# A change to a kernel

A Trainium2 kernel in raw Bass for eight cores. Each change is traced through the code before it is run; then its result is given, and at the end why.

## The inputs

From the reference program:

~~~python
kernel_name = 'mk_sandwich_d1_jaxref_1024_50769d'
def setup_inputs(seed: int = 0):
    np.random.seed(seed)
    _w = jnp.asarray
    def _L0_attn_setup():
        import jax, jax.numpy as jnp
        import numpy as np
        DIM = 1024
        HEADS = 16
        HEAD_DIM = DIM // HEADS
        SCALE = HEAD_DIM ** (-0.5)
        key = jax.random.key(seed)
        ks = jax.random.split(key, 6)
        B, N = (2, 2048)
        s = DIM ** (-0.5)
        return {'x': jax.random.normal(ks[0], (B, N, DIM), dtype=jnp.float32), 'Wq': jax.random.normal(ks[1], (DIM, DIM), dtype=jnp.float32) * s, 'Wk': jax.random.normal(ks[2], (DIM, DIM), dtype=jnp.float32) * s, 'Wv': jax.random.normal(ks[3], (DIM, DIM), dtype=jnp.float32) * s, 'Wo': jax.random.normal(ks[4], (DIM, DIM), dtype=jnp.float32) * s, 'bo': jnp.zeros((DIM,), dtype=jnp.float32)}
    _L0_attn_in = _L0_attn_setup()
    def _L0_ffn_setup():
        import jax, jax.numpy as jnp
        import numpy as np
        D_IN, D_HID = (1024, 4096)
        def _ternary(key, shape):
            return jax.random.randint(key, shape, -1, 2).astype(jnp.float32)
        def _tlin(x, w, s):
            return jnp.einsum('bsi,oi->bso', x, w) * s
        key = jax.random.key(seed)
        ks = jax.random.split(key, 12)
        inv = lambda fan: 1.0 / np.sqrt(fan).astype(np.float32)
        return {'x': jax.random.normal(ks[0], (4, 2048, D_IN), dtype=jnp.float32), 'w1_w': _ternary(ks[1], (D_HID, D_IN)), 'w1_s': jax.random.uniform(ks[2], (D_HID,), dtype=jnp.float32) * inv(D_IN), 'w2_w': _ternary(ks[3], (D_HID, D_IN)), 'w2_s': jax.random.uniform(ks[4], (D_HID,), dtype=jnp.float32) * inv(D_IN), 'h1_w': _ternary(ks[5], (D_HID, D_HID)), 'h1_s': jax.random.uniform(ks[6], (D_HID,), dtype=jnp.float32) * inv(D_HID), 'h2_w': _ternary(ks[7], (D_HID, D_HID)), 'h2_s': jax.random.uniform(ks[8], (D_HID,), dtype=jnp.float32) * inv(D_HID), 'w3_w': _ternary(ks[9], (D_IN, D_HID)), 'w3_s': jax.random.uniform(ks[10], (D_IN,), dtype=jnp.float32) * inv(D_HID)}
    _L0_ffn_in = _L0_ffn_setup()
    _d = {
        "L0_attn_x": _L0_attn_in["x"],
        "L0_attn_Wq": _L0_attn_in["Wq"],
        "L0_attn_Wk": _L0_attn_in["Wk"],
        "L0_attn_Wv": _L0_attn_in["Wv"],
        "L0_attn_Wo": _L0_attn_in["Wo"],
        "L0_attn_bo": _L0_attn_in["bo"],
        "L0_ffn_w1_w": _L0_ffn_in["w1_w"],
        "L0_ffn_w1_s": _L0_ffn_in["w1_s"],
        "L0_ffn_w2_w": _L0_ffn_in["w2_w"],
        "L0_ffn_w2_s": _L0_ffn_in["w2_s"],
        "L0_ffn_h1_w": _L0_ffn_in["h1_w"],
        "L0_ffn_h1_s": _L0_ffn_in["h1_s"],
        "L0_ffn_h2_w": _L0_ffn_in["h2_w"],
        "L0_ffn_h2_s": _L0_ffn_in["h2_s"],
        "L0_ffn_w3_w": _L0_ffn_in["w3_w"],
        "L0_ffn_w3_s": _L0_ffn_in["w3_s"],
    }
    _x0 = _d["L0_attn_x"]
    _d["L0_attn_x"] = jax.random.normal(jax.random.fold_in(jax.random.key(seed), 1), (8, 4096, 1024), dtype=_x0.dtype)
    del _x0
    return _d
~~~

## The kernel

This version passes the check below. Parts that the changes do not touch are left out, as marked.

~~~python
import numpy as np
import contextlib
import concourse.bass as bass
import concourse.mybir as mybir
from concourse.bass_utils import run_bass_kernel_spmd
F32 = mybir.dt.float32
BF16 = mybir.dt.bfloat16
AF = mybir.ActivationFunctionType
ALU = mybir.AluOpType
AX = mybir.AxisListType.X
D = 1024
DC = 8
HID = 4096
HC = 32
NP = 8
NG = 8
# ... lines 17 to 37 left out
    what, _ = step_kind(i)
# ... lines 39 to 44 left out
STEP_NO = {ki: n for n, ki in enumerate(STEPS)}
def w_index(i):
    what, n = step_kind(i)
# ... lines 48 to 68 left out
BACK_OF = {n if what == "conv" else w_index(STEPS[n][1]): m
           for m, (what, n) in enumerate(RING) if BACK[m]}
# ... lines 71 to 78 left out
def slots(k, i):
    if k < NG:
        return [k * 128 + s for s in range(slots_until(i - 1), slots_until(i))]
    if k == NG and i < 2:
        return [NG * 128 + i]
# ... lines 84 to 104 stand in the diff
    dram = lambda n, sh, dt=F32, kind="ExternalInput": nc.dram_tensor(n, sh, dt, kind=kind).ap()
    xS = dram("xS", [NG, 128, DC * 512])
    wvH = dram("wvH", [2, 128, DC * 512])
    wkq = dram("wkq", [NP, 128, 2 * DC * 128])
    woF = dram("woF", [DC, 128, D])
# ... lines 110 to 114 left out
    outT = dram("outT", [D, S], kind="ExternalOutput")
    wB = dram("wB", [WIDX, 128, 2048], BF16, kind="Internal")
    woB = dram("woB", [4, 128, 2048], BF16, kind="Internal")
    kD = dram("kD", [NP, 128, S], BF16, kind="Internal")
    qD = dram("qD", [NP, 128, S], BF16, kind="Internal")
    vD = dram("vD", [NP, 128, S], BF16, kind="Internal")
# ... lines 121 to 123 left out
    with ctx:
        sb = lambda n, sh, dt=F32: ctx.enter_context(nc.sbuf_tensor(n, sh, dt))
        sem = lambda n: ctx.enter_context(nc.semaphore(n))
        ones_b = sb("ones_b", [128, 128], BF16)
        ones_f = sb("ones_f", [128, 128], F32)
# ... lines 129 to 132 left out
        bo_sb = sb("bo_sb", [128, DC], F32)
        bo_c = sb("bo_c", [128, DC], F32)
        bsum = sb("bsum", [128, 2], F32)
        w1s_sb = sb("w1s_sb", [128, HC], F32)
        w2s_sb = sb("w2s_sb", [128, HC], F32)
# ... lines 138 to 140 left out
        w1h = sb("w1h", [128, HC], F32)
        w12h = sb("w12h", [128, HC], F32)
        negM = sb("negM", [128, NP * NG], F32)
# ... lines 144 to 150 left out
        kT = [sb(f"kT{i}", [128, S], BF16) for i in range(2)]
        vT = [sb(f"vT{i}", [128, S], BF16) for i in range(2)]
        qT = [sb(f"qT{i}", [128, 512], BF16) for i in range(2)]
# ... lines 154 to 158 left out
        att = [sb(f"att{i}", [128, 512], BF16) for i in range(NP)]
        lnb = sb("lnb", [128, 6 * 512], F32)
        LN = lambda i: lnb[:, 512 * i:512 * (i + 1)]
        psum = ctx.enter_context(nc.psum_tensor("psum", [128, 4096], F32))
        PB = lambda b: psum[:, 512 * b:512 * (b + 1)]
        actx = contextlib.ExitStack()
        sa = lambda n, sh, dt=F32: actx.enter_context(nc.sbuf_tensor(n, sh, dt))
        xn = sa("xn", [128, DC * S], BF16)
        XN = lambda c, a, b: xn[:, a // 512 * 4096 + c * 512 + a % 512:][:, 0:b - a]
        wvS = [sa(f"wvS{i}", [128, DC * 512], BF16) for i in range(2)]
# ... lines 169 to 176 stand in the diff
        hB = sf("hB", [128, HC * 512], BF16)
        gB = sf("gB", [128, HC * 512], BF16)
# ... lines 179 to 185 left out
        d_const = sem("d_const")
        d_x = [sem(f"d_x{i}") for i in range(NG)]
        d_wv = [sem(f"d_wv{i}") for i in range(2)]
        d_wkq = [sem(f"d_wkq{i}") for i in range(2)]
        d_wof = sem("d_wof"); d_wos = sem("d_wos")
# ... lines 191 to 197 stand in the diff
        d_wcb = [sem(f"d_wcb{i}") for i in range(NRING)]
        d_ml = sem("d_ml")
# ... lines 200 to 203 left out
        v_set = sem("v_set"); v_cst = sem("v_cst"); t_bo = sem("t_bo"); v_bo = sem("v_bo")
        s_sq = sem("s_sq"); t_st = sem("t_st"); v_m = sem("v_m"); v_t1 = sem("v_t1")
# ... lines 206 to 212 stand in the diff
        t_sc = sem("t_sc"); s_exp = sem("s_exp"); t_pv = sem("t_pv"); v_acc = sem("v_acc")
        v_f2 = sem("v_f2"); v_f3 = sem("v_f3"); t_rs = sem("t_rs")
# ... lines 215 to 225 left out
        def fw(k, i):
            return STEP_NO[(k, i)] + 1
# ... lines 228 to 235 stand in the diff
                if count["bd"]:
# ... lines 237 to 242 stand in the diff
                    t.wait_ge(v_var, s - 1)
                t.wait_ge(d_x[s], 16)
                for c in range(DC):
                    x = XN(c, s * 512, s * 512 + 512)
                    t.matmul(PB(b), ones_b[:, :], x, start=(c == 0), stop=(c == DC - 1))
                    t.wait_ge(s_sq, s * DC + c + 1)
                    o = (s * DC + c) % 12 * 512
                    t.matmul(PB(b + 1), ones_b[:, :], pT[:, o:o + 512],
                             start=(c == 0), stop=(c == DC - 1)).then_inc(t_st, 1)
            def v_step(n):
                z, h, ch = PROJ_NO[("v", n)], n // 16, n % 16 * 2
                t.wait_ge(d_wv[h], 16)
                if n < 16:
                    t.wait_ge(v_xn, DC * (ch // 4 + 1))
                for e in range(2):
                    if z > 0:
                        t.wait_ge(s_ev, 2 * z - 1 + e)
                    for c in range(DC):
                        m = t.matmul(PB(5 + e), XN(c, (ch + e) * 128, (ch + e) * 128 + 128),
# ... lines 262 to 264 left out
            def kq_step(n):
                z, p, s = PROJ_NO[("kq", n)], n // 8, n % 8
                t.wait_ge(d_wkq[p % 2], 16 * (p // 2 + 1))
                for e in range(2):
                    if z > 0:
                        t.wait_ge(s_ev, 2 * z - 1 + e)
                    for c in range(DC):
                        o = (e * DC + c) * 128
                        m = t.matmul(PB(5 + e), wkqS[p % 2][:, o:o + 128],
                                     XN(c, s * 512, s * 512 + 512),
# ... lines 275 to 286 stand in the diff
            def bound(p):
                t.wait_ge(v_dg, 4 * (p + 1))
                bank7_free()
                t.matmul(psum[:, 3584:3616], ones_f[:, :], dg[:, :], start=True, stop=True,
                         skip_group_check=True).then_inc(t_bd, 1)
                count["bd"] += 1
            def pv(g):
                n, c = g // 16, g % 16
# ... lines 295 to 300 stand in the diff
                    first, last = c == 0 and j == 0, c == 15 and j == 1
                    t.matmul(psum[0:64, 2048:2560], v[:, kc:kc + 64], pT[:, o:o + 512],
                             start=first, stop=last, skip_group_check=True, tile_position=(0, 0))
                    m = t.matmul(psum[64:128, 2048:2560], v[:, kc + 64:kc + 128],
                                 pT[:, o + 512:o + 1024],
                                 start=first, stop=last, skip_group_check=True, tile_position=(0, 64))
                m.then_inc(t_pv, 1)
            def attention(g):
                n, c = g // 16, g % 16
                if c == 1 and n > 0:
                    t.wait_ge(v_f3, n)
                    bank7_free()
                    for i, part in enumerate((accH, accL)):
                        t.matmul(psum[0:64, 3584:4096], ones_b[:, 0:64], part[:, 0:512],
                                 start=(i == 0), stop=(i == 1), skip_group_check=True,
                                 tile_position=(0, 0))
                        m = t.matmul(psum[64:128, 3584:4096], ones_b[:, 0:64], part[:, 512:1024],
                                     start=(i == 0), stop=(i == 1), skip_group_check=True,
                                     tile_position=(0, 64))
# ... lines 320 to 327 stand in the diff
                        kc = (2 * c + j) * 128
                        t.matmul(PB(2 * j), kT[n % 2][0:64, kc:kc + 128], qT[n % 2][0:64, :],
                                 start=True, stop=True, skip_group_check=True, tile_position=(0, 0))
                        t.matmul(PB(2 * j + 1), kT[n % 2][64:128, kc:kc + 128], qT[n % 2][64:128, :],
                                 start=True, stop=True, skip_group_check=True,
# ... lines 333 to 335 left out
                elif c == 2:
                    pv(g - 2)
# ... lines 338 to 370 stand in the diff
                    else:
                        kq_step(n)
                for n in NORM.get(a, []):
# ... lines 374 to 379 stand in the diff
                wr = ring[m % NRING]
                W = lambda c: wr[:, c * 128:(c + 1) * 128]
                t.wait_ge((d_wc if CAST[m] else d_wr)[m % NRING], 16 * loads(m))
                g = k - 1
                if what == "w3":
# ... lines 385 to 390 left out
                    if half == 0:
                        if j == 2 or j >= 5 or (k == NG + 1 and j > 2):
                            t.wait_ge(s_o, 8 * gg + j - 1)
                        elif j in (3, 4):
                            t.wait_ge(v_pj, 8 * g + 4 + j)
                    for c in range(16):
                        mm = t.matmul(PB(5 + j % 2), W(c), H(16 * half + c),
                                      start=(half == 0 and c == 0), stop=(half == 1 and c == 15),
                                      skip_group_check=True)
                    mm.then_inc(t_fw, 1)
                elif what == "wo":
                    for e in range(2):
# ... lines 403 to 405 left out
                        if j < 2:
                            if k == 1:
                                t.wait_ge(s_ev, 2 * len(PROJ))
# ... lines 409 to 412 left out
                        for c in range(DC):
                            mm = t.matmul(PB(6 - j % 2), W(e * DC + c), att[c][:],
                                          start=(c == 0), stop=(c == DC - 1), skip_group_check=True)
                        mm.then_inc(t_wo if e == 0 else t_fw, 1)
                elif what == "w12":
# ... lines 418 to 423 left out
                    for c in range(DC):
                        if n == 0:
                            t.wait_ge(v_l2, 8 * g + c + 1)
                        mm = t.matmul(PB(5), W(c), ln2b[c][:], start=(c == 0), stop=(c == DC - 1),
                                      skip_group_check=True)
# ... lines 429 to 435 left out
                else:
# ... lines 437 to 450 left out
                    for c in range(16):
                        mm = t.matmul(PB(5 + j % 2), W(c), src(16 * half + c),
                                      start=(half == 0 and c == 0), stop=(half == 1 and c == 15),
                                      skip_group_check=True)
# ... lines 455 to 462 left out
            def result_sums(gg):
# ... lines 464 to 466 left out
                else:
                    t.wait_ge(v_v2, NG)
                    t.wait_ge(s_fl, NP * NG)
# ... lines 470 to 503 left out
        def scalar(s):
# ... lines 505 to 510 left out
            def squares(i):
                s.wait_ge(d_x[i], 16)
                for c in range(DC):
# ... lines 514 to 517 left out
                    s.activation(out=pT[:, o:o + 512], in_=XN(c, i * 512, i * 512 + 512),
                                 func=AF.Square).then_inc(s_sq, 1)
# ... lines 520 to 525 left out
            def v_step(n):
                z = PROJ_NO[("v", n)]
                if n >= 2:
                    s.wait_ge(d_vst[n % 2], 16 * (n // 2))
                dst = vt[n % 2].rearrange("p (r c o) -> p r c o", c=2, o=128)
                for e in range(2):
                    s.wait_ge(t_ev, 2 * z + 1 + e)
                    s.activation(out=dst[:, :, e, :],
                                 in_=PB(5 + e).rearrange("p (r o) -> p r o", o=128),
                                 func=AF.Copy).then_inc(s_ev, 1)
# ... lines 536 to 547 stand in the diff
                s.activation(out=bnd2[:], in_=bnd2[:], func=AF.Ln, bias=epsT[:, 0:1]).then_inc(s_bl, 1)
                s.wait_ge(s_bl, p + 1)
                s.activation(out=bnd2[:], in_=bnd2[:], func=AF.Exp, scale=0.5).then_inc(s_bx, 1)
            def attention(g):
                n, c = g // 16, g % 16
                if c == 1 and n > 0:
# ... lines 554 to 557 left out
                    s.activation(out=recT[:], in_=PB(7), func=AF.Ln).then_inc(s_fl, 1)
                    s.wait_ge(s_fl, n)
                    s.activation(out=recT[:], in_=recT[:], func=AF.Exp, scale=-1.0).then_inc(s_rec, 1)
                if n < NP * NG:
                    if now[0] == GELU:
                        use(EXPLN)
                    if c == 0 and n < NP:
                        s.wait_ge(v_neg, n + 1)
                    col = (n % 8) * NG + n // 8
                    for j in range(2):
# ... lines 568 to 572 left out
                        s.activation(out=pT[:, o:o + 1024], in_=psum[:, j * 1024:(j + 1) * 1024],
# ... lines 574 to 580 left out
            for i in range(8):
                if i + 2 < 8:
                    squares(i + 2)
                if i + 1 < 8:
                    rstd(i + 1)
# ... lines 586 to 597 stand in the diff
                    else:
                        kq_step(n)
                if a in BOUND:
                    bound(BOUND[a])
            def step(k, i):
                what, n = step_kind(i)
                g = k - 1
                if what == "w3" and n % 2 == 1:
                    j = n // 2
                    s.wait_ge(t_fw, fw(k, i))
                    s.activation(out=G1(j), in_=PB(5 + j % 2), func=AF.Copy,
                                 scale=w3s_sb[:, j:j + 1])
                    s.activation(out=G1(8 + j), in_=PB(5 + j % 2), func=AF.Square,
                                 scale=w3s_sb[:, j:j + 1]).then_inc(s_o, 1)
                elif what == "wo":
                    for e in range(2):
                        j = 2 * n + e
                        s.wait_ge(v_pj, 8 * g + j + 1)
                        s.activation(out=G1(24 + j), in_=G1(16 + j), func=AF.Square).then_inc(s_psq, 1)
                elif what == "w12":
# ... lines 618 to 623 left out
                    s.activation(out=TM(4 + n % 2), in_=PB(5), func=AF.Tanh,
                                 scale=w1h[:, n:n + 1]).then_inc(s_th, 1)
# ... lines 626 to 642 left out
            for k in range(1, NG + 2):
                g = k - 1
                for i in range(NSTEP if k <= NG else 20):
                    if has_step(k, i):
                        step(k, i)
                    if k <= NG:
                        if i == 10:
# ... lines 650 to 653 left out
                            s.activation(out=LN(2), in_=PB(7), func=AF.Ln, scale=1.0 / D,
# ... lines 655 to 670 left out
                    if k <= NG:
                        if 11 <= i <= 14:
                            for j in (2 * (i - 11), 2 * (i - 11) + 1):
                                s.wait_ge(v_x2, 8 * g + j + 1)
                                s.activation(out=G1(24 + j), in_=TM(j),
                                             func=AF.Square).then_inc(s_xsq, 1)
                        gelus(k, i)
            result_rstd(NG - 1)
        def vector(v):
            v.memset(ones_b[:], 1.0).then_inc(v_set, 1)
            v.memset(ones_f[:], 1.0).then_inc(v_set, 1)
# ... lines 682 to 686 left out
            v.memset(selB[64:128, :], 1.0).then_inc(v_set, 1)
            for i in range(4):
# ... lines 689 to 706 stand in the diff
                if s >= 2:
                    v.wait_ge(d_m[s % 2], 16 * (s // 2))
                    v.wait_ge(v_u, DC * (s - 1))
                v.tensor_scalar(out=m, in0=PB(b), scalar1=1.0 / D, scalar2=None,
                                op0=ALU.mult).then_inc(v_m, 1)
                v.wait_ge(v_m, s + 1)
                v.tensor_tensor(out=rr, in0=m, in1=m, op=ALU.mult).then_inc(v_t1, 1)
                v.wait_ge(v_t1, s + 1)
                v.scalar_tensor_tensor(out=rr, in0=PB(b + 1), scalar=1.0 / D, in1=rr,
                                       op0=ALU.mult, op1=ALU.subtract).then_inc(v_var, 1)
            def normalise(s):
                m, rr = LN(s % 2), LN(2 + s % 2)
                v.wait_ge(s_rr, s + 1)
                if s > 0:
                    v.wait_ge(v_xn, DC * s)
                v.tensor_tensor(out=LN(4), in0=m, in1=rr, op=ALU.mult).then_inc(v_mr, 1)
                for c in range(DC):
# ... lines 724 to 726 left out
                    if n >= 2:
                        v.wait_ge(v_xn, n - 1)
                    v.tensor_tensor(out=u, in0=x, in1=rr, op=ALU.mult).then_inc(v_u, 1)
                    if c % 2 == 1:
                        for e in range(2):
                            x = XN(c - 1 + e, s * 512, s * 512 + 512)
                            u = LN(5) if e == 0 else recT[:]
                            if c == 1 and e == 0:
                                v.wait_ge(v_mr, s + 1)
# ... lines 736 to 757 stand in the diff
                    v.tensor_scalar(out=dg[:, 8 * i:8 * i + 8], in0=nrm[:, p % 2 * 8:p % 2 * 8 + 8],
                                    scalar1=quad[:, i:i + 1], scalar2=None,
                                    op0=ALU.mult).then_inc(v_dg, 1)
            def bound_2(p):
                v.wait_ge(t_bd, p + 1)
                if p > 0:
                    v.wait_ge(v_neg, p)
                v.tensor_reduce(out=kmax[:, 0:2],
                                in_=psum[:, 3584:3600].rearrange("p (h k) -> p h k", k=8),
                                axis=AX, op=ALU.max).then_inc(v_km, 1)
                v.wait_ge(v_km, p + 1)
                v.tensor_scalar(out=bnd[:], in0=psum[:, 3600:3608], scalar1=kmax[:, 0:1],
                                scalar2=None, op0=ALU.mult).then_inc(v_pa, 1)
                v.wait_ge(v_pa, p + 1)
                v.scalar_tensor_tensor(out=bnd2[:], in0=psum[:, 3608:3616], scalar=kmax[:, 1:2],
                                       in1=bnd[:], op0=ALU.mult, op1=ALU.max).then_inc(v_bd, 1)
            def bound_3(p):
                v.wait_ge(s_bx, p + 1)
                v.tensor_scalar(out=negM[:, p * NG:(p + 1) * NG], in0=bnd2[:], scalar1=-0.125,
                                scalar2=SHIFT, op0=ALU.mult, op1=ALU.add).then_inc(v_neg, 1)
            def wo_centre(c):
                w = lnb[:, 1024:2048]
                v.wait_ge(d_wof, 16 * (c + 1))
                if c > 0:
                    v.wait_ge(v_woc, c)
                v.tensor_reduce(out=wom[:, 0:1], in_=w, axis=AX, op=ALU.add).then_inc(v_wor, 1)
                v.wait_ge(v_wor, c + 1)
                v.tensor_scalar(out=wom[:, 1:2], in0=wom[:, 0:1], scalar1=1.0 / D, scalar2=None,
                                op0=ALU.mult).then_inc(v_wom, 1)
# ... lines 787 to 794 stand in the diff
            def add(g, j):
# ... lines 796 to 798 left out
                if c == 0:
                    if n > 0:
                        v.wait_ge(v_f3, n)
                    v.tensor_tensor(out=acc[:], in0=pT[:, o - 1024:o], in1=pT[:, o:o + 1024],
                                    op=ALU.add).then_inc(v_acc, 1)
                else:
                    v.wait_ge(v_acc, acc_no(g, j) - 1)
                    v.tensor_tensor(out=acc[:], in0=acc[:], in1=pT[:, o:o + 1024],
                                    op=ALU.add).then_inc(v_acc, 1)
            def second_half():
                if later[0] is not None:
                    g, later[0] = later[0], None
                    add(g, 1)
            def attention(g):
                n, c = g // 16, g % 16
                second_half()
                if c == 1 and n > 0:
                    v.wait_ge(s_rec, n)
                    if n > NP:
# ... lines 818 to 820 left out
                    v.tensor_tensor(out=att[(n - 1) % 8][:], in0=PB(4), in1=recT[:],
                                    op=ALU.mult).then_inc(v_att, 1)
                if n < NP * NG:
                    if c > 0:
                        add(g, 0)
                    later[0] = g
                if n < NP * NG and c == 15:
# ... lines 828 to 833 left out
                    v.tensor_tensor(out=accL[:], in0=acc[:], in1=accH[:],
                                    op=ALU.subtract).then_inc(v_f3, 1)
            variance(0)
            for s in range(8):
# ... lines 838 to 864 stand in the diff
                for n in NORM.get(a, []):
                    norm_max(n)
                if a + 1 in BOUND:
                    bound_1(BOUND[a + 1])
                if a in BOUND:
# ... lines 870 to 877 stand in the diff
                if what == "wo":
                    for e in range(2):
# ... lines 880 to 884 left out
                        v.tensor_scalar(out=G1(16 + j), in0=PB(6 - j % 2), scalar1=bo_c[:, j:j + 1],
                                        scalar2=None, op0=ALU.add).then_inc(v_pj, 1)
                elif what == "w12":
# ... lines 888 to 893 left out
                    v.scalar_tensor_tensor(out=TM(6 + n % 2), in0=TM(4 + n % 2), scalar=1.0,
                                           in1=PB(5), op0=ALU.add, op1=ALU.mult).then_inc(v_a, 1)
# ... lines 896 to 898 left out
                    v.scalar_tensor_tensor(out=H(n), in0=PB(6), scalar=w12h[:, n:n + 1],
                                           in1=TM(6 + n % 2), op0=ALU.mult,
                                           op1=ALU.mult).then_inc(v_h, 1)
                elif what in ("h1", "h2") and n % 2 == 1:
# ... lines 903 to 909 left out
                    v.tensor_scalar(out=TM(o % 4), in0=PB(5 + j % 2), scalar1=sc[:, j:j + 1],
                                    scalar2=None, op0=ALU.mult).then_inc(v_st, 1)
            def result_mean(gg):
                v.wait_ge(t_os1, gg + 1)
                v.wait_ge(v_l2, 8 * min(gg + 2, NG))
                v.tensor_scalar(out=LN(0), in0=PB(7), scalar1=1.0 / D, scalar2=None,
                                op0=ALU.mult).then_inc(v_m3, 1)
                v.wait_ge(v_m3, gg + 1)
                v.tensor_tensor(out=LN(1), in0=LN(0), in1=LN(0), op=ALU.mult).then_inc(v_t3, 1)
            def result_variance(gg):
                v.wait_ge(t_os2, gg + 1)
                v.wait_ge(v_t3, gg + 1)
                v.scalar_tensor_tensor(out=LN(2), in0=PB(7), scalar=1.0 / D, in1=LN(1),
                                       op0=ALU.mult, op1=ALU.subtract).then_inc(v_v3, 1)
            def result_mean_rstd(gg):
                v.wait_ge(s_rro, gg + 1)
                v.tensor_tensor(out=LN(3), in0=LN(0), in1=LN(2), op=ALU.mult).then_inc(v_mr3, 1)
            def result(gg, j):
# ... lines 928 to 931 left out
                v.tensor_tensor(out=u, in0=G1(j), in1=LN(2), op=ALU.mult).then_inc(v_r1, 1)
# ... lines 933 to 935 left out
                v.tensor_tensor(out=u, in0=u, in1=LN(3), op=ALU.subtract).then_inc(v_r2, 1)
                v.wait_ge(v_r2, n + 1)
                v.wait_ge(d_x2l[j % 2], 16 * (n // 2 + 1))
                v.tensor_tensor(out=x2l[j % 2][:], in0=u, in1=x2l[j % 2][:],
                                op=ALU.add).then_inc(v_res, 1)
            for k in range(1, NG + 2):
                g = k - 1
                for i in range(NSTEP if k <= NG else 20):
                    if has_step(k, i):
                        step(k, i)
                    if k <= NG:
                        if i == 10:
# ... lines 948 to 950 left out
                            v.tensor_tensor(out=LN(1), in0=LN(0), in1=LN(0),
                                            op=ALU.mult).then_inc(v_m2, 1)
                        if 11 <= i <= 14:
# ... lines 954 to 957 left out
                            for j in (2 * (i - 11), 2 * (i - 11) + 1):
                                if j >= 2:
                                    v.wait_ge(v_x2, 8 * g + j - 1)
                                v.tensor_tensor(out=LN(4 + j % 2), in0=G1(16 + j), in1=LN(2),
                                                op=ALU.mult).then_inc(v_u1, 1)
                            for j in (2 * (i - 11), 2 * (i - 11) + 1):
                                v.wait_ge(v_u1, 8 * g + j + 1)
                                v.wait_ge(d_xl[j // 4], 16 * (g + 1))
                                v.tensor_tensor(out=TM(j), in0=LN(4 + j % 2), in1=TM(j),
                                                op=ALU.add).then_inc(v_x2, 1)
                        if i == 16:
# ... lines 969 to 971 left out
                            v.scalar_tensor_tensor(out=LN(2), in0=PB(7), scalar=1.0 / D, in1=LN(1),
                                                   op0=ALU.mult, op1=ALU.subtract).then_inc(v_v2, 1)
# ... lines 974 to 976 left out
                            v.tensor_tensor(out=LN(3), in0=LN(0), in1=LN(2),
                                            op=ALU.mult).then_inc(v_mr2, 1)
                        if 16 <= i <= 19:
                            for j in (2 * (i - 16), 2 * (i - 16) + 1):
                                if j >= 2:
                                    v.wait_ge(v_l2, 8 * g + j - 1)
                                v.tensor_tensor(out=LN(4 + j % 2), in0=TM(j), in1=LN(2),
                                                op=ALU.mult).then_inc(v_u2, 1)
                            if i == 16:
                                v.wait_ge(v_mr2, g + 1)
                            for j in (2 * (i - 16), 2 * (i - 16) + 1):
                                v.wait_ge(v_u2, 8 * g + j + 1)
                                v.tensor_tensor(out=ln2b[j][:], in0=LN(4 + j % 2), in1=LN(3),
                                                op=ALU.subtract).then_inc(v_l2, 1)
# ... lines 991 to 1018 left out
        def gpsimd(e):
            def x_in(s):
                e.dma_start(out=xn[:, s * 4096:(s + 1) * 4096], in_=xS[s]).then_inc(d_x[s], 16)
            def wv_in(h):
                e.dma_start(out=wvS[h][:], in_=wvH[h]).then_inc(d_wv[h], 16)
            def wkq_in(p):
                if p >= 2:
# ... lines 1026 to 1037 stand in the diff
                e.dma_start(out=ring[m % NRING][:], in_=wF[RING[m][1]]).then_inc(d_wc[m % NRING], 16)
# ... lines 1039 to 1045 stand in the diff
                    convert_out(m - 2)
                if m < NPRE:
# ... lines 1048 to 1055 stand in the diff
                    m = NPRE + n
                    ring_free(e, m)
# ... lines 1058 to 1065 left out
            def result_out(gg, j):
                e.wait_ge(v_res, 8 * gg + j + 1)
                e.dma_start(out=outT[j * 128:(j + 1) * 128, gg * 512:(gg + 1) * 512],
                            in_=x2l[j % 2][:]).then_inc(d_os[j % 2], 16)
                if j + 2 < DC:
# ... lines 1071 to 1077 stand in the diff
                g = k - 1
                for i in range(NSTEP if k <= NG else 20):
# ... lines 1080 to 1110 left out
        def sync(y):
            for (dst, src) in [(bo_sb, bo_r), (w1s_sb, w1s), (w2s_sb, w2s), (h1s_sb, h1s),
                               (h2s_sb, h2s), (w3s_sb, w3s)]:
                y.dma_start(out=dst[:], in_=src).then_inc(d_const, 16)
            def v_store(n):
                h, ch = n // 16, n % 16 * 2
                y.wait_ge(s_ev, 2 * PROJ_NO[("v", n)] + 2)
                y.dma_start(out=vD[4 * h:4 * h + 4, :, ch * 128:ch * 128 + 256]
                            .rearrange("r p t -> p r t"),
                            in_=vt[n % 2].rearrange("p (r t) -> p r t", t=256)
                            ).then_inc(d_vst[n % 2], 16)
# ... lines 1122 to 1143 stand in the diff
                y.dma_start(out=lnb[:, 1024:2048], in_=woF[c]).then_inc(d_wof, 16)
            def wo_out(c):
                y.wait_ge(v_woc, c + 1)
                for st in range(4):
                    y.dma_start(out=woB[st].rearrange("p (e c o) -> p e c o", c=DC, o=128)[:, :, c, :],
                                in_=woc[:, st * 256:(st + 1) * 256].rearrange("p (e o) -> p e o", o=128)
                                ).then_inc(d_wos, 16)
            for s in range(8):
                y.wait_ge(v_m, s + 1)
                y.dma_start(out=mD[s], in_=LN(s % 2)).then_inc(d_m[s % 2], 16)
# ... lines 1154 to 1160 stand in the diff
            for a in range(16 * NP):
                for what, n in AFTER.get(a, []):
                    if what == "v":
                        v_store(n)
                    else:
# ... lines 1166 to 1176 stand in the diff
                    return
                m = NPRE + n
# ... lines 1179 to 1198 left out
            for k in range(1, NG + 2):
                for i in range(NSTEP if k <= NG else 20):
# ... lines 1201 to 1206 left out
                    for a in slots(k, i):
                        if a % 16 == 10 and a // 16 + 1 < NP * NG:
# ... lines 1209 to 1216 left out
def kernel(L0_attn_x, L0_attn_Wq, L0_attn_Wk, L0_attn_Wv, L0_attn_Wo, L0_attn_bo,
# ... lines 1218 to 1221 left out
    B, S, _ = x.shape
# ... lines 1223 to 1235 left out
        blocks(f(L0_ffn_h2_w), 2048)], axis=0)
# ... lines 1237 to 1258 left out
~~~

## The check

Each version is built for the chip and then run in the instruction-level simulator with its race detector on. The run must end, and the outputs must be finite and agree with the reference within bounds. A version can fail by a data race, a semaphore race, a deadlock, NaN or inf, wrong values, a read of memory that it has not written, or a refusal by the build. The simulator fills memory that was never written with NaN and refuses most reads of bytes that still belong to an earlier tile.

## Change 1, to the kernel above

~~~diff
--- before.py
+++ after.py
@@ -84,21 +84,22 @@
     return []
 PROJ = []
 for s in range(8):
-    PROJ += [("v", 2 * s), ("v", 2 * s + 1), ("kq", s), ("kq", 8 + s)]
-LATER = []
-for p in range(2, NP):
-    LATER += [("kq", 8 * p + s) for s in range(8)]
-    if p < 4:
-        LATER += [("v", 16 + 8 * (p - 2) + n) for n in range(8)]
-PROJ += LATER
+    PROJ += [("v", 2 * s), ("v", 2 * s + 1), ("kq", s)]
+AFTER = {}
+for n in range(8):
+    AFTER.setdefault(n * 10 // 8, []).append(("kq", 8 + n))
+MIDDLE = [("kq", 16 + s) for s in range(8)] + [("v", 16 + n) for n in range(4)] + \
+         [("kq", 24 + s) for s in range(8)] + [("v", 20 + n) for n in range(12)] + \
+         [("kq", 32 + s) for s in range(8)]
+for n, x in enumerate(MIDDLE):
+    AFTER.setdefault(10 + n * 48 // 40, []).append(x)
+for n in range(24):
+    AFTER.setdefault(58 + 2 * n, []).append(("kq", 40 + n))
+PROJ += [x for a in sorted(AFTER) for x in AFTER[a]]
 PROJ_NO = {x: n for n, x in enumerate(PROJ)}
-AFTER = {}
-for n, x in enumerate(LATER):
-    AFTER.setdefault(n * 57 // 40 if n < 40 else 57 + 2 * (n - 40), []).append(x)
-KQ = [n for what, n in PROJ if what == "kq"]
-KQ_NO = {n: o for o, n in enumerate(KQ)}
-NORM = {a + 1: [n for what, n in x if what == "kq"] for a, x in AFTER.items()}
-BOUND = {a + 3: n // 8 for a, x in AFTER.items() for what, n in x if what == "kq" and n % 8 == 7}
+KQ_NO = {n: n for n in range(64)}
+NORM = {a + 2: [n for what, n in x if what == "kq"] for a, x in AFTER.items()}
+BOUND = {a + 4: n // 8 for a, x in AFTER.items() for what, n in x if what == "kq" and n % 8 == 7}
 def build(S=4096):
     assert S == 512 * NG
     nc = bass.Bass("TRN2", target_bir_lowering=False)
@@ -169,8 +170,9 @@
         wkqS = [sa(f"wkqS{i}", [128, 2 * DC * 128], BF16) for i in range(2)]
         kqt = [sa(f"kqt{i}", [128, 512], BF16) for i in range(4)]
         vt = [sa(f"vt{i}", [128, 1024], BF16) for i in range(2)]
-        nsq = [sa(f"nsq{i}", [128, 512], BF16) for i in range(4)]
-        woc = vt[0]
+        nsqk = [sa(f"nsqk{i}", [128, 512], BF16) for i in range(3)]
+        nsqq = [sa(f"nsqq{i}", [128, 512], BF16) for i in range(3)]
+        woc = sa("woc", [128, 1024], BF16)
         actx.close()
         bctx = contextlib.ExitStack()
         sf = lambda n, sh, dt=F32: bctx.enter_context(nc.sbuf_tensor(n, sh, dt))
@@ -191,7 +193,8 @@
         d_kqs = [sem(f"d_kqs{i}") for i in range(4)]
         d_vst = [sem(f"d_vst{i}") for i in range(2)]
         d_m = [sem(f"d_m{i}") for i in range(2)]
-        d_kv = [sem(f"d_kv{i}") for i in range(2)]
+        d_kq = [sem(f"d_kq{i}") for i in range(2)]
+        d_v = [sem(f"d_v{i}") for i in range(2)]
         d_wr = [sem(f"d_wr{i}") for i in range(NRING)]
         d_wc = [sem(f"d_wc{i}") for i in range(NRING)]
         d_wb = [sem(f"d_wb{i}") for i in range(NRING)]
@@ -206,7 +209,7 @@
         v_var = sem("v_var"); s_ln = sem("s_ln"); s_rr = sem("s_rr"); v_mr = sem("v_mr")
         v_u = sem("v_u"); v_xn = sem("v_xn")
         t_ev = sem("t_ev"); s_ev = sem("s_ev")
-        v_nsq = sem("v_nsq"); t_nm = sem("t_nm"); v_nr = sem("v_nr"); v_dg = sem("v_dg")
+        v_nsq = sem("v_nsq"); s_nsq = sem("s_nsq"); t_nm = sem("t_nm"); v_nr = sem("v_nr"); v_dg = sem("v_dg")
         t_bd = sem("t_bd"); v_km = sem("v_km"); v_pa = sem("v_pa"); v_bd = sem("v_bd")
         s_bl = sem("s_bl"); s_bx = sem("s_bx"); v_neg = sem("v_neg")
         v_wor = sem("v_wor"); v_wom = sem("v_wom"); v_woc = sem("v_woc")
@@ -228,8 +231,14 @@
         def acc_no(g, j):
             n, c = g // 16, g % 16
             return 31 * n + (1 if c == 0 else 2 * c + j)
+        def kq_tile(n, e):
+            if n < 8 and e == 0:
+                return kT[0][:, n * 512:(n + 1) * 512]
+            if n == 0:
+                return qT[0][:]
+            return kqt[(2 * n + e) % 4][:]
         def tensor(t):
-            count = {"nm": 0, "bd": 0, "rs": 0}
+            count = {"nm": 0, "bd": 0, "rs": 0, "bo": 0}
             def bank7_free():
                 if count["nm"]:
                     t.wait_ge(v_nr, count["nm"])
@@ -237,6 +246,8 @@
                     t.wait_ge(v_bd, count["bd"])
                 if count["rs"]:
                     t.wait_ge(s_fl, count["rs"])
+                if count["bo"]:
+                    t.wait_ge(v_bo, 1)
             def stats(s):
                 b = 2 * (s % 2)
                 if s >= 2:
@@ -275,12 +286,12 @@
                                      start=(c == 0), stop=(c == DC - 1))
                     m.then_inc(t_ev, 1)
             def norms(n):
-                o = KQ_NO[n]
-                t.wait_ge(v_nsq, 2 * o + 2)
+                t.wait_ge(v_nsq, n + 1)
+                t.wait_ge(s_nsq, n + 1)
                 bank7_free()
                 for i, (sl, e) in enumerate([(selA, 0), (selB, 0), (selA, 1), (selB, 1)]):
                     m = t.matmul(psum[32 * i:32 * i + 32, 3584:4096], sl[:, :],
-                                 nsq[(2 * o + e) % 4][:], start=True, stop=True,
+                                 (nsqq if e else nsqk)[n % 3][:], start=True, stop=True,
                                  skip_group_check=True, tile_position=(0, 32 * i))
                 m.then_inc(t_nm, 1)
                 count["nm"] += 1
@@ -295,6 +306,8 @@
                 if c == 0 and n > 0:
                     t.wait_ge(v_att, n)
                 v = vT[n % 2]
+                if c == 0:
+                    t.wait_ge(d_v[n % 2], 16 * (n // 2 + 1))
                 for j in range(2):
                     t.wait_ge(s_exp, 2 * g + 1 + j)
                     o, kc = (g % 3) * 2048 + j * 1024, (2 * c + j) * 128
@@ -320,8 +333,10 @@
                     m.then_inc(t_rs, 1)
                     count["rs"] += 1
                 if n < NP * NG:
-                    if c == 0:
-                        t.wait_ge(d_kv[n % 2], 48 * (n // 2 + 1))
+                    if g == 0:
+                        t.wait_ge(s_ev, 2 * PROJ_NO[("kq", 7)] + 2)
+                    elif c == 0:
+                        t.wait_ge(d_kq[n % 2], 32 * ((n + 1) // 2))
                     for j in range(2):
                         if g > 0:
                             t.wait_ge(s_exp, 2 * g - 1 + j)
@@ -338,33 +353,29 @@
                     pv(g - 1)
                 elif c > 2:
                     pv(g - 1)
+            def bias_sum():
+                t.wait_ge(v_cst, 3)
+                bank7_free()
+                t.matmul(psum[:, 3584:3585], ones_f[:, :], bsum[:, 0:1], start=True, stop=True,
+                         skip_group_check=True).then_inc(t_bo, 1)
+                count["bo"] = 1
             t.wait_ge(v_set, 8)
-            t.wait_ge(v_cst, 3)
-            t.matmul(psum[:, 3584:3585], ones_f[:, :], bsum[:, 0:1], start=True,
-                     stop=True).then_inc(t_bo, 1)
             stats(0)
             stats(1)
             for s in range(8):
                 if s + 2 < 8:
                     stats(s + 2)
-                if s == 0:
-                    t.wait_ge(v_bo, 2)
                 if s >= 2:
                     norms(s - 2)
-                    norms(8 + s - 2)
                 v_step(2 * s)
                 v_step(2 * s + 1)
                 kq_step(s)
-                kq_step(8 + s)
-            for s in (6, 7):
-                norms(s)
-                norms(8 + s)
+            norms(6)
+            norms(7)
             bound(0)
             t.wait_ge(v_var, 8)
             for a in range(16 * NP):
                 attention(a)
-                if a == 0:
-                    bound(1)
                 for what, n in AFTER.get(a, []):
                     if what == "v":
                         v_step(n)
@@ -374,6 +385,8 @@
                     norms(n)
                 if a in BOUND:
                     bound(BOUND[a])
+                if a == 4:
+                    bias_sum()
             def step(k, i):
                 what, n = step_kind(i)
                 m = NPRE + STEP_NO[(k, i)]
@@ -536,12 +549,17 @@
             def kq_step(n):
                 z = PROJ_NO[("kq", n)]
                 for e in range(2):
-                    m = 2 * KQ_NO[n] + e
+                    m = 2 * n + e
                     if m >= 4:
                         s.wait_ge(d_kqs[m % 4], 16 * (m // 4))
-                        s.wait_ge(v_nsq, m - 3)
+                    if e == 0 and n >= 10:
+                        s.wait_ge(v_nsq, n - 1)
                     s.wait_ge(t_ev, 2 * z + 1 + e)
-                    s.activation(out=kqt[m % 4][:], in_=PB(5 + e), func=AF.Copy).then_inc(s_ev, 1)
+                    if e == 1:
+                        if n >= 3:
+                            s.wait_ge(t_nm, n - 2)
+                        s.activation(out=nsqq[n % 3][:], in_=PB(6), func=AF.Square).then_inc(s_nsq, 1)
+                    s.activation(out=kq_tile(n, e), in_=PB(5 + e), func=AF.Copy).then_inc(s_ev, 1)
             def bound(p):
                 use(EXPLN)
                 s.wait_ge(v_bd, p + 1)
@@ -586,12 +604,9 @@
                 v_step(2 * i)
                 v_step(2 * i + 1)
                 kq_step(i)
-                kq_step(8 + i)
             bound(0)
             for a in range(16 * NP):
                 attention(a)
-                if a == 0:
-                    bound(1)
                 for what, n in AFTER.get(a, []):
                     if what == "v":
                         v_step(n)
@@ -689,18 +704,20 @@
                 m = v.memset(quad[32 * i:32 * i + 1, i:i + 1], 1.0)
             v.memset(epsT[:], EPS).then_inc(v_set, 1)
             v.wait_ge(v_set, 8)
-            v.wait_ge(d_const, 16 * 6)
-            v.tensor_scalar(out=w1h[:], in0=w1s_sb[:], scalar1=0.5, scalar2=None,
-                            op0=ALU.mult).then_inc(v_cst, 1)
-            v.wait_ge(v_cst, 1)
-            v.tensor_tensor(out=w12h[:], in0=w1h[:], in1=w2s_sb[:], op=ALU.mult).then_inc(v_cst, 1)
-            v.tensor_reduce(out=bsum[:, 0:1], in_=bo_sb[:], axis=AX, op=ALU.add).then_inc(v_cst, 1)
-            v.wait_ge(t_bo, 1)
-            v.tensor_scalar(out=bsum[:, 1:2], in0=psum[:, 3584:3585], scalar1=1.0 / D, scalar2=None,
-                            op0=ALU.mult).then_inc(v_bo, 1)
-            v.wait_ge(v_bo, 1)
-            v.tensor_scalar(out=bo_c[:], in0=bo_sb[:], scalar1=bsum[:, 1:2], scalar2=None,
-                            op0=ALU.subtract).then_inc(v_bo, 1)
+            def constants():
+                v.wait_ge(d_const, 16 * 6)
+                v.tensor_scalar(out=w1h[:], in0=w1s_sb[:], scalar1=0.5, scalar2=None,
+                                op0=ALU.mult).then_inc(v_cst, 1)
+                v.wait_ge(v_cst, 1)
+                v.tensor_tensor(out=w12h[:], in0=w1h[:], in1=w2s_sb[:], op=ALU.mult).then_inc(v_cst, 1)
+                v.tensor_reduce(out=bsum[:, 0:1], in_=bo_sb[:], axis=AX, op=ALU.add).then_inc(v_cst, 1)
+            def bias_centre():
+                v.wait_ge(t_bo, 1)
+                v.tensor_scalar(out=bsum[:, 1:2], in0=psum[:, 3584:3585], scalar1=1.0 / D,
+                                scalar2=None, op0=ALU.mult).then_inc(v_bo, 1)
+                v.wait_ge(v_bo, 1)
+                v.tensor_scalar(out=bo_c[:], in0=bo_sb[:], scalar1=bsum[:, 1:2], scalar2=None,
+                                op0=ALU.subtract).then_inc(v_bo, 1)
             def variance(s):
                 b, m, rr = 2 * (s % 2), LN(s % 2), LN(2 + s % 2)
                 v.wait_ge(t_st, DC * (s + 1))
@@ -736,22 +753,19 @@
                             v.wait_ge(v_u, n + e)
                             v.tensor_tensor(out=x, in0=u, in1=LN(4), op=ALU.subtract).then_inc(v_xn, 1)
             def norm_squares(n):
-                z = PROJ_NO[("kq", n)]
-                for e in range(2):
-                    m = 2 * KQ_NO[n] + e
-                    v.wait_ge(s_ev, 2 * z + 1 + e)
-                    if m >= 4:
-                        v.wait_ge(t_nm, (m - 4) // 2 + 1)
-                    v.tensor_tensor(out=nsq[m % 4][:], in0=kqt[m % 4][:], in1=kqt[m % 4][:],
-                                    op=ALU.mult).then_inc(v_nsq, 1)
+                v.wait_ge(s_ev, 2 * PROJ_NO[("kq", n)] + 1)
+                if n >= 3:
+                    v.wait_ge(t_nm, n - 2)
+                v.tensor_tensor(out=nsqk[n % 3][:], in0=kq_tile(n, 0), in1=kq_tile(n, 0),
+                                op=ALU.mult).then_inc(v_nsq, 1)
             def norm_max(n):
-                v.wait_ge(t_nm, KQ_NO[n] + 1)
+                v.wait_ge(t_nm, n + 1)
                 if n >= 16 and n % 8 == 0:
                     v.wait_ge(v_dg, 4 * (n // 8 - 1))
                 v.tensor_reduce(out=nrm[:, n % 16:n % 16 + 1], in_=PB(7), axis=AX,
                                 op=ALU.max).then_inc(v_nr, 1)
             def bound_1(p):
-                v.wait_ge(v_nr, 16 if p < 2 else 8 * (p + 1))
+                v.wait_ge(v_nr, 8 * (p + 1))
                 if p > 0:
                     v.wait_ge(t_bd, p)
                 for i in range(4):
@@ -787,8 +801,6 @@
                 v.wait_ge(v_wom, c + 1)
                 if c > 0:
                     v.wait_ge(d_wos, 16 * 4 * c)
-                else:
-                    v.wait_ge(d_vst[0], 16 * 16)
                 v.tensor_scalar(out=woc[:], in0=w, scalar1=wom[:, 1:2], scalar2=None,
                                 op0=ALU.subtract).then_inc(v_woc, 1)
             later = [None]
@@ -838,27 +850,20 @@
                 if s + 1 < 8:
                     variance(s + 1)
                 normalise(s)
-                for n in (s, 8 + s):
-                    if s >= 2:
-                        norm_max(n - 2)
-                    if s >= 1:
-                        norm_squares(n - 1)
+                if s >= 2:
+                    norm_max(s - 2)
+                if s >= 1:
+                    norm_squares(s - 1)
             norm_max(6)
             norm_squares(7)
-            norm_max(14)
-            norm_squares(15)
             norm_max(7)
-            norm_max(15)
             bound_1(0)
             bound_2(0)
             bound_3(0)
-            bound_1(1)
             for a in range(16 * NP):
                 attention(a)
-                if a == 0:
-                    bound_2(1)
-                if a == 1:
-                    bound_3(1)
+                if a == 2:
+                    constants()
                 for what, n in AFTER.get(a, []):
                     if what == "kq":
                         norm_squares(n)
@@ -870,8 +875,10 @@
                     bound_2(BOUND[a])
                 if a - 1 in BOUND:
                     bound_3(BOUND[a - 1])
-                if 48 <= a < 112 and a % 8 == 6:
-                    wo_centre((a - 48) // 8)
+                if a == 5:
+                    bias_centre()
+                if a % 6 == 5 and a < 48:
+                    wo_centre(a // 6)
             def step(k, i):
                 what, n = step_kind(i)
                 g = k - 1
@@ -1026,12 +1033,11 @@
                     e.wait_ge(t_ev, 2 * PROJ_NO[("kq", 8 * (p - 2) + 7)] + 2)
                 e.dma_start(out=wkqS[p % 2][:], in_=wkq[p]).then_inc(d_wkq[p % 2], 16)
             x_in(0)
+            wkq_in(0)
             wv_in(0)
-            x_in(1)
-            wkq_in(0)
+            for s in range(1, 8):
+                x_in(s)
             wkq_in(1)
-            for s in range(2, 8):
-                x_in(s)
             wv_in(1)
             def convert(m):
                 ring_free(e, m)
@@ -1039,7 +1045,7 @@
             def convert_out(m):
                 e.wait_ge(d_wc[m % NRING], 16 * loads(m))
                 e.dma_start(out=wB[RING[m][1]], in_=ring[m % NRING][:]).then_inc(d_wcb[m % NRING], 16)
-            e.wait_ge(d_x[7], 16)
+            e.wait_ge(d_v[0], 16)
             wkq_in(2)
             for m in range(NPRE + 2):
                 if m >= 2:
@@ -1048,8 +1054,8 @@
                     if m >= 8:
                         e.wait_ge(s_exp, 7 * (m - 8) + 1)
                     convert(m)
-                if m in (1, 11, 18, 24, 29):
-                    wkq_in(3 + (1, 11, 18, 24, 29).index(m))
+                if m in (11, 14, 18, 25, 29):
+                    wkq_in(3 + (11, 14, 18, 25, 29).index(m))
             def weights_in(n):
                 k, i = STEPS[n]
                 if is_cast(k, i):
@@ -1071,7 +1077,8 @@
                     x2_in(gg, j + 2)
             for r in range(4):
                 e.wait_ge(d_kqs[r], 16 * 32)
-            e.wait_ge(v_nsq, 128)
+            e.wait_ge(v_nsq, 64)
+            e.wait_ge(t_nm, 64)
             for r in range(2):
                 e.wait_ge(d_vst[r], 16 * 16)
             for k in range(1, NG + 2):
@@ -1122,22 +1129,23 @@
             def kq_store(n):
                 p, s = n // 8, n % 8
                 for e, dst in enumerate((kD, qD)):
-                    m = 2 * KQ_NO[n] + e
                     y.wait_ge(s_ev, 2 * PROJ_NO[("kq", n)] + 1 + e)
                     y.dma_start(out=dst[p, :, s * 512:(s + 1) * 512],
-                                in_=kqt[m % 4][:]).then_inc(d_kqs[m % 4], 16)
+                                in_=kq_tile(n, e)).then_inc(d_kqs[(2 * n + e) % 4], 16)
             def kvq_in(n):
                 k, p = n // 8, n % 8
                 if n >= 2:
                     y.wait_ge(t_pv, 16 * (n - 1))
                 if k == 0:
                     for r in range(4):
-                        y.wait_ge(d_kqs[r], 16 * 4 * max(p + 1, 2))
+                        y.wait_ge(d_kqs[r], 16 * 4 * (p + 1))
                     for r in range(2):
                         y.wait_ge(d_vst[r], 16 * (8 if p < 4 else 16))
-                y.dma_start(out=kT[n % 2][:], in_=kD[p]).then_inc(d_kv[n % 2], 16)
-                y.dma_start(out=qT[n % 2][:], in_=qD[p, :, k * 512:(k + 1) * 512]).then_inc(d_kv[n % 2], 16)
-                y.dma_start(out=vT[n % 2][:], in_=vD[p]).then_inc(d_kv[n % 2], 16)
+                if n > 0:
+                    y.dma_start(out=kT[n % 2][:], in_=kD[p]).then_inc(d_kq[n % 2], 16)
+                    y.dma_start(out=qT[n % 2][:],
+                                in_=qD[p, :, k * 512:(k + 1) * 512]).then_inc(d_kq[n % 2], 16)
+                y.dma_start(out=vT[n % 2][:], in_=vD[p]).then_inc(d_v[n % 2], 16)
             def wo_in(c):
                 if c > 0:
                     y.wait_ge(v_woc, c)
@@ -1154,7 +1162,6 @@
                 v_store(2 * s)
                 v_store(2 * s + 1)
                 kq_store(s)
-                kq_store(8 + s)
             kvq_in(0)
             for r in range(2):
                 y.wait_ge(d_m[r], 16 * 4)
@@ -1166,11 +1173,14 @@
                         kq_store(n)
                 if a % 16 == 10:
                     kvq_in(a // 16 + 1)
-                if 48 <= a < 112 and a % 8 == 0:
-                    if a > 48:
-                        wo_out((a - 48) // 8 - 1)
-                    wo_in((a - 48) // 8)
-            wo_out(DC - 1)
+                if a % 6 == 2 and a < 50:
+                    if a == 2:
+                        y.wait_ge(v_xn, 8 * DC)
+                    else:
+                        wo_out(a // 6 - 1)
+                    wo_in(a // 6)
+                elif a == 50:
+                    wo_out(DC - 1)
             def weights_in(n):
                 k, i = STEPS[n]
                 if is_cast(k, i):
~~~

### Trace

1. The diff, hunk by hunk.
   - Schedule tables: PROJ, AFTER, MIDDLE, KQ_NO, and NORM at a+2, BOUND at a+4.
   - SBUF: `nsq` splits into `nsqk` and `nsqq`, three each; `woc` gets its own tile.
   - Semaphores: `d_kv` splits into `d_kq` and `d_v`; `s_nsq` is added.
   - `kq_tile` puts the k tiles of kq 0..7 in kT[0] and q tile 0 in qT[0].
   - Tensor: `count["bo"]`, a new wait in `bank7_free`, new `norms` waits, new `attention` waits, and `bias_sum` after a == 4 on bank 7.
   - Scalar: Square of bank 6 into `nsqq`.
   - Vector: `constants` after a == 2, `bias_centre` after a == 5, `wo_centre` at a = 5, 11, …, 47.
   - GpSimd: load order and waits.
   - Sync: `kvq_in` without k/q loads for n = 0, and the Wo traffic moved earlier.

2. Tables. `n * 10 // 8` for n = 0..7 gives 0, 1, 2, 3, 5, 6, 7, 8, so kq 8, 9, 10, 11 sit at a = 0..3 and kq 12..15 at 5..8. MIDDLE has 8+4+8+12+8 = 40 entries at 10 + floor(1.2n), that is 10..56. The last 24 are at 58..104. The kq numbers ascend through PROJ, so `KQ_NO = {n: n}` is right. NORM[2] = [8], NORM[3] = [9], NORM[4] = [10], NORM[5] = [11], NORM[7] = [12]. The first BOUND entry is 8+4 = 12, for p = 1.

3. Is a kqt slot overwritten while its store or its square still reads it? For kq n, m = 2n+e. Scalar waits `d_kqs[m % 4]` at 16*(m//4), which counts every earlier store of that residue, since stores from kT[0] and qT[0] use the same residues. For n = 10, e = 0, slot 0 last held kq 8's k tile. `s.wait_ge(v_nsq, n - 1)` asks for 9, which is the square of kq 8. Kq 8 itself takes slot 0 fresh, because earlier k tiles went to kT[0]. Both readers are covered.

4. Do the three-slot squares hold? Kq 3 rewrites slot 0 after `t_nm >= 1` on both Scalar and Vector, which is norms(0). Tensor issues norms(0) at s = 2, before kq_step(3), and norms(0) needs v_nsq 1 and s_nsq 1, which come from kq 0. The prologue moves on. In the loop, kq n needs norms(n-3), issued at least one attention index earlier, since spacing is at least one per kq and NORM lags by two.

5. First reads of kT[0], qT[0], vT[0]. Tensor at g = 0 waits `s_ev` at 2*PROJ_NO(kq 7)+2, and ScalarE is a strict FIFO whose increments fire on completion, so all eight k tiles and q tile 0 are written. V comes with `d_v[0] >= 16` before pv at c == 0. For n = 1, `d_kq[1] >= 32*(2//2)` = 32, two DMAs; for n = 2, `d_kq[0] >= 32*(3//2)` = 32, matching the skipped first load. These counts agree with the loads issued.

6. Bank 7 in the attention loop. Its users are norms, bound, row sums and now `bias_sum`. `bias_sum` is issued by Tensor at the end of a = 4 and sets `count["bo"] = 1`. From then on `bank7_free` emits `t.wait_ge(v_bo, 1)`. Who raises v_bo, and when? The old increments ahead of the prologue were moved into `bias_centre`, and no printed line elsewhere raises v_bo. Vector runs `bias_centre` at a == 5.

7. Tensor at a = 5, in program order: attention(5), kq_step(12), then `for n in NORM.get(a, [])` gives norms(11). Norms(11) calls `bank7_free` before its matmuls, so Tensor waits for v_nr ≥ 11 and then for v_bo ≥ 1. Only after this do the four matmuls run, the last with `.then_inc(t_nm, 1)`. Norms 0..7 ran in the prologue, 8 at a = 2, 9 at 3 and 10 at 4, so t_nm stands at 11.

8. Vector at a = 5, in program order: attention(5), norm_squares(12), then `for n in NORM.get(a, [])` gives norm_max(11), whose first line is `v.wait_ge(t_nm, n + 1)`, that is 12. The BOUND tests at 5 find nothing. Only after these comes `if a == 5: bias_centre()`, with its `t.wait`-side partner t_bo already raised at a = 4.

9. Could another line release either side? The twelfth t_nm increment comes only from norms(11), since `norms` is the printed source of t_nm and is called once per kq. The first v_bo increment comes after norm_max(11) on the same queue. The Trainium skill states that VectorE's queue is strict FIFO and that matmuls start and complete in program order, so neither engine passes its wait. Tensor needs v_bo 1, Vector needs t_nm 12, and each stands behind the other's wait. The cycle holds on every schedule.

10. Does either engine stop earlier? `constants` at a = 2 waits for d_const 96, six loads issued first by sync, and raises v_cst to 3, which `bias_sum` needs at a = 4. Norm_max(10) at a = 4 precedes `bias_sum` and needs norms(10), whose `bank7_free` is still without v_bo. Everything up to a = 4 can proceed.

11. Remaining places. SBUF grows by 2 KiB for `woc` and 2 KiB for the six square tiles; the total cannot be formed from the printed lines. `wo_in` overwrites lnb columns 1024:2048, LN(2) and LN(3), after `v_xn >= 64`, so all normalising is finished. GpSimd's wait on `d_v[0] >= 16` is met by kvq_in(0), which needs only prologue stores: four per kqs residue (64) and eight per vst residue.

12. Weighing. The slots, the store counts and the first reads of kT[0] close. The wait of steps 7 to 9 does not: Tensor before norms(11) and Vector before `bias_centre` hold each other at a = 5 regardless of timing. The unseen space total is only a possibility. The forecast is a deadlock.

Verdict before the run: it deadlocks (chance of passing: 3 in 100).

### Result

The version deadlocked.

~~~text
DeadlockException: Deadlock detected!
simulate(): machine quiescent with 5 timeline(s) still parked — deadlock:
  Core 0: PE waits for DVE, DVE waits for PE.
  Core 0: PE is stuck at I-975 (EventSemaphore, just before kernel.py:293): v_bo (Sem162) is 0 and must be >= 1. DVE I-54223 (TensorScalarPtr, kernel.py:716) would add 1, but comes 3 instructions after I-54220, where DVE is stuck; 1 more instruction would add to it.
  Core 0: DVE is stuck at I-54220 (EventSemaphore, just before kernel.py:765): t_nm (Sem177) is 11 and must be >= 12. PE I-979 (Matmult, kernel.py:293) would add 1, but comes 4 instructions after I-975, where PE is stuck; 52 more instructions would add to it.
  Core 0: PL is stuck at I-65554 (EventSemaphore, just before kernel.py:1044): s_exp (Sem191) is 12 and must be >= 15. ACT I-42405 (Activation, kernel.py:591) would add 1, but comes 3 instructions after I-42402, where ACT is stuck; 2035 more instructions would add to it.
  Core 0: ACT is stuck at I-42402 (EventSemaphore, just before kernel.py:591): t_sc (Sem190) is 12 and must be >= 13. PE I-982 (Matmult, kernel.py:346) would add 1, but comes 7 instructions after I-975, where PE is stuck; 2035 more instructions would add to it.
  Core 0: SP is stuck at I-67142 (EventSemaphore, just before kernel.py:1133): s_ev (Sem174) is 58 and must be >= 59. ACT I-42413 (Activation, kernel.py:562) would add 1, but comes 11 instructions after I-42402, where ACT is stuck; 133 more instructions would add to it.
~~~

## Trying a fix

Steps 7 to 9 found this fault. PE at I-975 waits in norms(11) for v_bo, which is 0. DVE at I-54220 waits in norm_max(11) for t_nm 12, which stands at 11, ahead of bias_centre. Calling bias_centre at a == 4 puts it first.

~~~diff
--- before.py
+++ after.py
@@ -876,5 +876,5 @@
                 if a - 1 in BOUND:
                     bound_3(BOUND[a - 1])
-                if a == 5:
+                if a == 4:
                     bias_centre()
                 if a % 6 == 5 and a < 48:
~~~

At a == 4 Vector waits for t_bo only after norm_max(10), so v_nr reaches 11 and bias_sum can issue. Then v_bo rises before norm_max(11), and Tensor passes norms(11). Counts and memory stay as they were, and the second v_bo increment follows the first. The later norm, bound, store and Wo orders close on the printed lines. A race or wrong value behind the early stop remains the main risk. Chance of passing: 84 in 100.

The patched version passed the check.

The run confirms that the cycle on v_bo and t_nm was the fault and that it hid no other that the check finds; the patched version was not run on a chip. The patch cures it and keeps the change's aims. It adds one order that the change did not have: Vector's `attention(5)` now stands behind Tensor's `bias_sum()`. Calling `bias_centre()` at a == 5 right after `attention(5)`, before `norm_max(11)`, would also break the cycle.

## Why change 1 failed

The deciding rule comes from the code: each engine stands at a wait whose increment lies behind the other's wait. Both engines keep their order, as step 9 says from the skill page, so a chip should hang too (not run).

Before the change, the bias sum and its reads came ahead of any norm on both engines, with `t.wait_ge(v_bo, 2)` at s == 0, and `bank7_free` had no v_bo wait.

The trace in hindsight. The forecast was right, and by the right cause. Steps 6 to 9 decided it, and the patched version, which moves the one call, passes.

One slip is in step 8: "its `t.wait`-side partner t_bo"; the wait is Vector's own, `v.wait_ge(t_bo, 1)`, and Tensor raises t_bo. The conclusion does not depend on it.

The other counts recheck, among them NORM[5] = [11] and 64 and 128 for the prologue stores. Step 11's open space total is settled by the result: the version built. The patched version keeps the square slots, the store counts and the early kT[0] reads that steps 3 to 5 closed.

To carry over. When a producer and its consumer are moved into loop iterations on two in-order engines and a shared-bank guard gains a wait on the consumer, check that the consumer's engine reaches its increment before any wait on work behind that guard.
